# A change to a kernel

A Trainium2 kernel in raw Bass. Each change is traced through the code before it is run; then its result is given, and at the end why.

## The inputs

From the reference program:

~~~python
kernel_name = 'mk_flamingo_gated_d1_seqx_r4_57fc34'
~~~

The reference program's inputs, by name, type and shape:

~~~text
x: float32 [4, 512, 256]
ctx_2048: float32 [4, 512, 512]
mask_BxS2_ik0: int32 [4, 512]
g_xattn: float32 [1]
g_ffn: float32 [1]
L0_xattn_b: float32 [1]
L0_ffn_w_gate: int32 [768, 256]
L0_ffn_w_up: int32 [768, 256]
L0_ffn_w_down: int32 [256, 768]
~~~

## The kernel

This version passes the check below. Parts that the changes do not touch are left out, as marked.

~~~python
from contextlib import ExitStack
import concourse.bass as bass
from concourse import mybir
F32 = mybir.dt.float32
F16 = mybir.dt.float16
BF16 = mybir.dt.bfloat16
I32 = mybir.dt.int32
ALU = mybir.AluOpType
ACT = mybir.ActivationFunctionType
AX = mybir.AxisListType
P = 128
NH, DH = 8, 32
HG = P // DH
NG = NH // HG
NPART = 3
# ... lines 16 to 22 left out
SQUARES = 512
# ... lines 24 to 27 left out
WIDE = "wide_"
FILL_FROM = 1
ON_ACT = ((1, 1), (2, 0), (2, 1), (3, 0), (3, 1))
class Plan:
    def __init__(self, steps, n_early, early_banks, banks, emptied_by):
        self.emptied_by = emptied_by
        self.nth, self.of_kind, self.fill, self.who, self.rank = {}, {}, {}, [], []
        self.banks, self.before, last = [], [], {}
        for place, step in enumerate(steps):
# ... lines 37 to 41 left out
            if engine is not None:
                n = self.fill[step] = len(self.who)
                choice = early_banks if place < n_early else banks
                bank = choice[n % len(choice)]
# ... lines 46 to 50 left out
    def bank(self, step):
        return self.banks[self.fill[step]]
    def filled(self, step):
        return self.fill[step] + 1
    def emptied(self, step):
        n = self.fill[step]
        return self.emptied_by[self.who[n]], self.rank[n]
# ... lines 58 to 61 left out
        mine = [n for n, b in enumerate(self.banks) if b == bank]
# ... lines 63 to 65 left out
    if kind in ("mask_t", "k_stack", "flag_sum", "row_max", "attn_t", "k_block", "fill_t"):
        return "act" if kind == "k_stack" and step[1:] in ON_ACT else "dve"
    if kind in ("mask_rows", "max_t", "q_wide", "n_t"):
# ... lines 69 to 75 left out
def stats_of(which, r):
    first = r - r % 2
    return first if which == 1 and r in STATS_PAIRS.get((1, first), ()) else r
def halves_of(step):
    kind, which, r = step
# ... lines 81 to 83 left out
CODES = {"br": "bias_row", "mc": "mask_cast", "mt": "mask_t", "eb": "exp_bias", "fr": "fill_row", "ft": "fill_t",
         "wu": "warm_up", "wc": "w_cast", "wn": "w_turn", "sq": "squares", "ck": "check", "fs": "flag_sum",
         "ys": "y_scale", "sa": "stats1", "sb": "stats2", "na": "norm1", "nb": "norm2", "ha": "high1", "hb": "high2",
         "la": "low1", "lb": "low2", "du": "dup", "kp": "k_parts", "kr": "k_rest", "ks": "k_stack", "qs": "q_stack",
         "qn": "q_turn", "rm": "row_max", "mx": "max_t", "sc": "scores", "wo": "weigh_o", "wd": "weigh_d",
         "oc": "o_copy", "at": "attn_t", "nt": "n_t", "nn": "n_turn", "hi": "hidden", "pr": "product",
         "hs": "h_split", "do": "down", "fi": "finish", "jp": "jump"}
ORDER = {
    "sp": """
# ... lines 93 to 136 stand in the diff
    r, dot, i = (code[2:] or "0").partition(".")
    r, i = int(r), int(i or 0)
    b, half = divmod(r, 2)
    if name[-1] in "12" and name[:-1] in ("stats", "high", "low"):
        return name[:-1], int(name[-1]), r
    if name in ("q_stack", "attn_t"):
        return name, b, 2 * half + i
# ... lines 144 to 162 left out
def wide_steps(B, MT, NC):
    R = 2 * B
# ... lines 165 to 171 left out
        for half in range(2):
# ... lines 173 to 184 left out
def flamingo_block_kernel(nc, x, ctx, mask, g_xattn, g_ffn, attn_b, w_gate, w_up, w_down, out):
    B, S, D = x.shape
    SK = ctx.shape[1]
    HID = w_gate.shape[0]
    QT, NC, MT, KD = S // P, SK // P, HID // P, D // P
    LAST = NC - 1
    NT, R, SH = B * QT, 2 * B, S // 2
# ... lines 192 to 194 left out
    with stack:
        def sb(name, shape, dt):
            return stack.enter_context(nc.sbuf_tensor(name, shape, dt))
        def sem(name):
            return stack.enter_context(nc.semaphore(name))
        x_sb = sb("x_sb", [P, NT, D], F32)
        kv = sb("kv", [P, B, 2 * D], F32)
        kv_rest = sb("kv_rest", [P, LAST, 2 * D], F32)
        NLB = 4
        norm32 = sb("norm32", [P, NLB, 2, D], F32)
        norm16 = sb("norm16", [P, 2, 2, 2, D], F16)
        q_parts = sb("q_parts", [P, NLB, 2 * NH, 2, 2, DH], F16)
        k_parts = sb("k_parts", [P, 2, NH, 2, 2, DH], F16)
        q_stacks = sb("q_stacks", [P, B, QT, NH, P], F16)
# ... lines 209 to 215 stand in the diff
        w_d_t = sb("w_d_t", [P, KD, MT, P], F16)
        n_t16 = sb("n_t16", [P, 2, 2, 2 * KD, P], F16)
        NHB = 4
        tanh_h = sb("tanh_h", [P, 2, SH], F32)
# ... lines 220 to 231 stand in the diff
        neg_half = sb("neg_half", [P, 4], F32)
        gates = sb("gates", [P, 3], F32)
        tanh_g = sb("tanh_g", [P, 2], F32)
        y_scale = sb("y_scale", [P, 1], F32)
# ... lines 236 to 249 left out
        dump = kv_rest[:, 1:LAST, :].rearrange("p c d -> p (c d)").rearrange("p (b d) -> p b d", b=B)
        NZERO = B * NC + NSUMS
        checks = sb("checks", [P, NZERO + B], F32)
        verdict = sb("verdict", [1, 4], F32)
        wide_flag = sb("wide_flag", [1, 1], I32)
        max_c = sb("max_c", [P, QT, NH, NC], F32)
        neg_max = sb("neg_max", [P, QT, NH], F32)
# ... lines 257 to 263 stand in the diff
        neg_count = sb("neg_count", [1, NF], F32)
        share = sb("share", [1, NF], F32)
        fill_row = sb("fill_row", [P, NF, P], F16)
# ... lines 267 to 269 left out
        max_cols16 = sb("max_cols16", [P, QT, P], F16)
# ... lines 271 to 285 left out
        WORK, SCORES, O_BANK, HID_BANKS, Y_BANK = (0, 1), (2, 3), 4, (5, 6), 7
        def bank32(n):
            return ps[:, n, :]
# ... lines 289 to 294 left out
        def sums_at(wide):
            return bank32(HID_BANKS[0])[:, 0:SH] if wide else bank32(O_BANK)[:, SH:2 * SH]
        x_loaded = [sem(f"x_loaded{r}") for r in range(R)]
        kv_loaded = [sem(f"kv_loaded{b}") for b in range(B)]
        kv_rest_loaded = sem("kv_rest_loaded")
        mask_row_loaded, bias_row_ready = sem("mask_row_loaded"), sem("bias_row_ready")
        fill_row_ready = sem("fill_row_ready")
# ... lines 302 to 308 stand in the diff
        dve_done = sem("dve_done")
        mask_cast, bias_split = sem("mask_cast"), sem("bias_split")
        key_bias_ready, exp_bias_ready = sem("key_bias_ready"), sem("exp_bias_ready")
        checks_made, squares_summed = sem("checks_made"), sem("squares_summed")
        flag_ready = sem("flag_ready")
        k_high, k_low = sem("k_high"), sem("k_low")
        var_ready, rstd_ready = sem("var_ready"), sem("rstd_ready")
        normed1, normed2 = sem("normed1"), sem("normed2")
        norm_high, norm_low, q_doubled = sem("norm_high"), sem("norm_low"), sem("q_doubled")
        w_cast, w_wide_cast = sem("w_cast"), sem("w_wide_cast")
        work_filled = sem("work_filled")
# ... lines 320 to 330 stand in the diff
        stored = sem("stored")
        last_finished, last_stored = sem("last_finished"), sem("last_stored")
        narrow, steps, n_early = narrow_orders(NC)
        wide = wide_steps(B, MT, NC)
        plan = Plan(steps + wide, n_early, WORK + HID_BANKS, WORK, emptied_by)
# ... lines 336 to 338 left out
        def ln_slot(kind, which, r):
            pre = WIDE if kind.startswith(WIDE) else ""
            return norm_place[f"{pre}norm{which}", r] % NLB
        def norm_before(kind, which, r):
            pre = WIDE if kind.startswith(WIDE) else ""
# ... lines 344 to 352 left out
        def wait_norm_used(eng, kind, which, r):
            before = norm_before(kind, which, r)
# ... lines 355 to 361 left out
            elif w == 1:
                if (WIDE + "q_wide", p // 2, NG - 1) in plan.nth:
                    eng.wait_ge(work_filled, plan.filled((WIDE + "q_wide", p // 2, NG - 1)))
            else:
                eng.wait_ge(work_filled, plan.filled((WIDE + "n_t", p)))
# ... lines 367 to 381 left out
        def q_stack_out(step):
            _, b, qt = step
            return (q_stacks[:, b, qt, :, :],
                    bank16(plan.bank(step)).rearrange("p (h k) -> p h k", h=NH))
        def k_half_out(step):
            _, b, g = step
            return (k_stacks[:, b, g * HG:(g + 1) * HG, :],
                    bank32(plan.bank(step)).rearrange("p (h k) -> p h k", h=HG))
        def wide_weights_out(step):
            wh, part = divmod(step[1], 2)
            w, half = divmod(wh, 2)
            M2 = MT // 2
            got = bank32(plan.bank(step))[:, 0:M2 * P].rearrange("p (m k) -> p m k", m=M2)
# ... lines 395 to 406 left out
        def _(sp):
# ... lines 408 to 429 left out
            def run(steps):
                for step in steps:
# ... lines 432 to 456 left out
                    elif kind == "load":
# ... lines 458 to 460 left out
                        if b >= 1:
                            used = plan.nth[WIDE + "weigh_d", b - 1, 1, NG - 1, NC - 1]
                            sp.wait_ge(weighed, used + 1)
# ... lines 464 to 481 left out
            store_rows(R - 1, last_stored)
            sp.wait_ge(last_stored, 16)
            sp.wait_ge(stored, 16 * (R - 1))
# ... lines 485 to 505 stand in the diff
                for step in steps:
                    kind = step[0].removeprefix(WIDE)
                    if kind == "stats":
# ... lines 509 to 525 left out
                    elif kind == "norm2":
                        r = step[1]
                        slot = ln_slot(step[0], 2, r)
                        pre = step[0].replace("norm2", "stats")
                        pool.wait_ge(rstd_ready, plan.nth[pre, 2, r] + 1)
                        wait_norm_used(pool, step[0], 2, r)
                        for i in range(2):
                            ins = pool.tensor_scalar(norm32[:, slot, i, :], x_sb[:, 2 * r + i, :],
                                                     neg_mean[:, small(2, r), i:i + 1], rstd[:, small(2, r), i:i + 1],
                                                     ALU.add, ALU.mult)
# ... lines 536 to 538 left out
                        full, high, low = norm_parts(step)
                        pool.tensor_tensor(low, full, high, ALU.subtract).then_inc(norm_low, 1)
                    elif kind == "k_parts" and step[1]:
                        b = step[1]
# ... lines 543 to 554 stand in the diff
                        pool.wait_ge(h_high, n + 1)
                        pool.tensor_tensor(h16[:, r % 2, m, 1, :], h32[:, n % NHB, :], h16[:, r % 2, m, 0, :],
                                           ALU.subtract).then_inc(h_low, 1)
            mine = narrow["pool"]
# ... lines 559 to 567 left out
        def _(act):
            act.dma_start(mask_row[:, :, :], mask[:, LAST * P:SK].unsqueeze(0)).then_inc(mask_row_loaded, 16)
            act.dma_start(mask_raw[:, :], mask.rearrange("b (c k) -> (b c) k", k=P)).then_inc(mask_loaded, 16)
            act.wait_ge(pool_done, CONSTS)
            act.activation(max_sel16[:, :, :], head_rows[:, :].unsqueeze(2).to_broadcast((P, NH, P)), ACT.Copy
                           ).then_inc(selector_ready, 1)
            def run(steps):
                for step in steps:
                    kind, is_wide = step[0].removeprefix(WIDE), step[0].startswith(WIDE)
                    if kind == "high":
                        _, which, r = step
                        wait_normed(act, ("stats", which, r))
                        old = r - (NLB if which == 1 else 2)
                        if old >= 0:
                            if which == 2 and old in N_BY_DMA:
                                act.wait_ge(n_turned[old], 16)
                            elif which == 1 and old >= Q_BY_DMA:
                                act.wait_ge(q_turned[2 * old], 16)
                                act.wait_ge(q_turned[2 * old + 1], 16)
                            else:
                                act.wait_ge(work_filled, plan.filled(
                                    ("q_stack", old // 2, 2 * (old % 2) + 1) if which == 1 else ("n_t", old)))
                        full, high, _ = norm_parts(step)
                        act.activation(high, full, ACT.Copy).then_inc(norm_high, 1)
# ... lines 592 to 617 left out
                    elif kind == "squares":
# ... lines 619 to 621 left out
                        if i < NSUMS - 1:
                            w, part = divmod(i, MT * D // SQUARES)
# ... lines 624 to 633 left out
                    elif kind == "q_wide":
                        act.wait_ge(work_filled, plan.filled(step))
                        act.activation(q_wide[:, step[2], :], bank32(plan.bank(step)),
                                       ACT.Copy).then_inc(emptied_by["act"], 1)
                    elif kind == "max_t":
                        n = plan.nth[step]
                        act.wait_ge(work_filled, plan.filled(step))
                        if is_wide:
                            act.activation(max_rows[:, n % 2, :], bankb(plan.bank(step))[:, 0:SH],
                                           ACT.Copy).then_inc(emptied_by["act"], 1)
                        else:
                            act.activation(max_rows16[:, n % 2, :], bank16(plan.bank(step))[:, 0:SH],
                                           ACT.Copy).then_inc(emptied_by["act"], 1)
                    elif kind == "scores":
                        b, c, j = step[1], step[4], plan.nth[step]
                        act.wait_ge(scores_filled, j + 1)
                        act.wait_ge(key_bias_ready if is_wide else exp_bias_ready, 1)
                        if j >= NPB:
                            act.wait_ge(weighed, (j - NPB) // 2 + 1)
                        n = b * NC + c
# ... lines 654 to 683 stand in the diff
                        if r >= 2:
                            act.wait_ge(hid_filled, plan.nth[step[0].replace("n_t", "hidden"), r - 2, MT - 1] + 1)
                        if is_wide:
                            act.activation(n_t32[:, r % 2, :, :].rearrange("p k (t s) -> p k t s", t=2),
                                            bank32(plan.bank(step)).rearrange("p (k t s) -> p k t s", k=KD, t=2),
                                           ACT.Copy).then_inc(emptied_by["act"], 1)
                        else:
                            act.activation(n_t16[:, r % 2, :, :, :].rearrange("p t k s -> p k t s"),
                                            bank16(plan.bank(step)).rearrange("p (k t s) -> p k t s", k=2 * KD, t=2),
                                           ACT.Copy).then_inc(emptied_by["act"], 1)
# ... lines 694 to 700 left out
                    elif kind == "h_split":
                        _, r, m = step
# ... lines 703 to 706 left out
                        act.activation(h16[:, r % 2, m, 0, :], h32[:, n % NHB, :], ACT.Copy).then_inc(h_high, 1)
# ... lines 708 to 717 left out
        def _(dve):
            count = [0]
            def mine(ins):
                ins.then_inc(dve_done, 1)
                count[0] += 1
            def wait_mine():
                dve.wait_ge(dve_done, count[0])
# ... lines 725 to 763 left out
            def run(steps):
                for step in steps:
                    kind, is_wide = step[0].removeprefix(WIDE), step[0].startswith(WIDE)
                    if kind == "stats":
                        _, which, r = step
                        halves = halves_of(step)
                        if which == 1:
                            for h in halves:
# ... lines 772 to 778 stand in the diff
                        wait_mine()
                        for h in halves:
                            for i in range(2):
# ... lines 782 to 784 left out
                        if which == 2 or norm1_on_pool((step[0].replace("stats", "norm1"), r)):
                            mine(dve.tensor_scalar(neg_mean[:, at, :], mv[:, at, :, 0], -1.0, None, ALU.mult))
# ... lines 787 to 789 left out
                    elif kind == "norm1" and not norm1_on_pool(step):
                        r = step[1]
                        slot = ln_slot(step[0], 1, r)
                        dve.wait_ge(rstd_ready, plan.nth[step[0].replace("norm1", "stats"), 1, r] + 1)
# ... lines 794 to 796 left out
                        for i in range(2):
                            ins = dve.tensor_scalar(norm32[:, slot, i, :], x_sb[:, 2 * r + i, :],
                                                    mv[:, small(1, r), i, 0:1], rstd[:, small(1, r), i:i + 1],
                                                    ALU.subtract, ALU.mult)
                        ins.then_inc(normed1, 1)
                    elif kind == "dup":
                        r = step[1]
                        dve.wait_ge(norm_low, plan.nth["low", 1, r] + 1)
                        src, dst = (q_parts[:, r % NLB, :, a, :, :].rearrange("p h l d -> p h (l d)")
# ... lines 806 to 817 stand in the diff
                        mine(dve.reciprocal(share[:, :], neg_count[:, :]))
                        wait_mine()
                        dve.scalar_tensor_tensor(out=fill_row[0:1, :, :], in0=mask_row[:, FILL_FROM:B, :], scalar=1.0,
                                                 in1=share[:, :].unsqueeze(2).to_broadcast((1, NF, P)),
                                                 op0=ALU.subtract, op1=ALU.mult).then_inc(fill_row_ready, 1)
                    elif kind == "fill_t":
                        dve.wait_ge(work_filled, plan.filled(step))
                        dve.tensor_tensor(fillers[:, :, :],
                                          bank32(plan.bank(step))[:, 0:NF * P].rearrange("p (b k) -> p b k", b=NF),
                                          last_mask[:, FILL_FROM:B].unsqueeze(2).to_broadcast((P, NF, P)),
                                          ALU.mult).then_inc(emptied_by["dve"], 1)
# ... lines 829 to 842 left out
                    elif kind == "k_parts":
                        b = step[1]
                        dve.wait_ge(kv_loaded[b], 16)
                        full, high, _ = key_parts(b)
                        if b >= 2:
                            dve.wait_ge(work_filled, plan.filled(("k_stack", b - 2) if b - 2 < FILL_FROM else ("k_stack", b - 2, 1)))
# ... lines 849 to 891 left out
                    elif kind == "k_block":
                        _, b, c, g = step
# ... lines 894 to 898 left out
                        ins.then_inc(emptied_by["dve"], 1)
                    elif kind == "row_max":
                        _, b, c, qt, g = step
                        dve.wait_ge(work_filled, plan.filled(step))
                        h, first = 2 * b + qt // 2, qt % 2 == 0 and g == 0
# ... lines 904 to 908 left out
                        else:
                            if first and h == 0:
                                dve.wait_ge(zeros_written, 1)
                            if first and h >= 2:
                                dve.wait_ge(work_filled, plan.filled(("max_t", h - 2)))
                            dst = max_cols16[:, qt, g * HG:(g + 1) * HG]
                        dve.tensor_reduce(dst, bank32(plan.bank(step)).rearrange("p (h k) -> p h k", h=HG),
                                          AX.X, ALU.max, negate=not is_wide).then_inc(emptied_by["dve"], 1)
                    elif kind == "max_split":
# ... lines 918 to 920 left out
                        dve.wait_ge(*plan.emptied((row_max, b, LAST, 2 * (h % 2) + 1, NG - 1)))
                        before = plan.of_kind["max_t"][plan.nth[WIDE + "max_t", h] - 2]
                        dve.wait_ge(work_filled, plan.filled(before))
# ... lines 924 to 929 left out
                        wait_mine()
                        mine(dve.tensor_copy(max_parts[:, qts, 1, :], max_rest[:, qts, :]))
                        wait_mine()
# ... lines 933 to 953 stand in the diff
                        got = bank32(HID_BANKS[n % 2])
                        dve.wait_ge(tanh_done, n + 1)
                        mine(dve.scalar_tensor_tensor(out=gated[:, n % 2, :], in0=tanh_h[:, n % 2, :], scalar=1.0,
                                                      in1=got[:, 0:SH], op0=ALU.add, op1=ALU.mult))
                        wait_mine()
                        if is_wide:
# ... lines 960 to 966 left out
                        dve.scalar_tensor_tensor(out=dst, in0=got[:, SH:2 * SH],
                                                 scalar=0.5 * W_SCALE * W_SCALE * H_SHRINK, in1=gated[:, n % 2, :],
                                                 op0=ALU.mult, op1=ALU.mult).then_inc(h_made, 1)
# ... lines 970 to 993 left out
        def _(pe):
# ... lines 995 to 999 left out
            def open_work(step):
                last = plan.last_user(step)
# ... lines 1002 to 1004 left out
            def run(steps):
                for step in steps:
                    kind, is_wide = step[0].removeprefix(WIDE), step[0].startswith(WIDE)
                    of = lambda name: step[0].replace(kind, name)
# ... lines 1009 to 1029 left out
                    elif kind == "q_stack":
                        _, b, qt = step
# ... lines 1032 to 1061 left out
                    elif kind == "w_wide":
                        wh, part = divmod(step[1], 2)
                        w, half = divmod(wh, 2)
# ... lines 1065 to 1071 left out
                    elif kind == "q_wide":
                        _, b, g = step
# ... lines 1074 to 1080 left out
                    elif kind == "k_block":
                        _, b, c, g = step
# ... lines 1083 to 1087 left out
                    elif kind == "row_max":
                        _, b, c, qt, g = step
# ... lines 1090 to 1118 left out
                    elif kind == "max_t":
# ... lines 1120 to 1123 left out
                        else:
                            pe.wait_ge(*plan.emptied(("row_max", h // 2, LAST, 2 * (h % 2) + 1, NG - 1)))
# ... lines 1126 to 1131 left out
                        ins.then_inc(work_filled, 1)
                    elif kind == "scores":
                        _, b, half, g, c, pair = step
                        j = plan.nth[step]
                        if j == 0 or is_wide:
                            pe.wait_ge(selector_ready, 2 if is_wide else 1)
                        if j >= 2:
                            pe.wait_ge(exp_done, j - 1)
                        pe.wait_ge(*plan.emptied((of("max_t"), 2 * b + half)))
                        rows = plan.nth[of("max_t"), 2 * b + half] % 2
                        at = slice(half * SH, (half + 1) * SH)
                        for i in range(2):
# ... lines 1144 to 1151 left out
                            ins = pe.matmul(dst, (max_sel if is_wide else max_sel16)[:, h, :],
                                            (max_rows if is_wide else max_rows16)[:, rows, :], start=False, stop=True,
                                            skip_group_check=True)
                        ins.then_inc(scores_filled, 1)
                    elif kind in ("weigh_o", "weigh_d"):
                        _, b, half, g, c = step
                        values = kind == "weigh_o"
# ... lines 1159 to 1170 stand in the diff
                            pr = probs[:, (j0 + j // 2) % NPB, (j % 2) * SH:(j % 2 + 1) * SH]
                            if values:
                                ins = pe.matmul(bank32(O_BANK)[part, 0:SH],
                                                chunk_kv(b, c)[:, D + h * DH:D + (h + 1) * DH], pr,
# ... lines 1175 to 1194 stand in the diff
                    elif kind == "n_t":
                        r = step[1]
                        n = open_work(step)
                        if is_wide:
                            pe.wait_ge(normed2, plan.nth[of("norm2"), r] + 1)
# ... lines 1200 to 1213 left out
                        ins.then_inc(work_filled, 1)
                    elif kind == "hidden":
                        _, r, m = step
                        n = plan.nth[step]
                        if m == 0:
                            if not is_wide and r in N_BY_DMA:
                                pe.wait_ge(n_turned[r], 16)
                            else:
                                pe.wait_ge(*plan.emptied((of("n_t"), r)))
                            if r == 0:
                                if is_wide:
                                    for i in range(12):
                                        pe.wait_ge(*plan.emptied((of("w_wide"), i)))
                                    pe.wait_ge(o_copied, len(plan.of_kind["o_copy"]))
# ... lines 1228 to 1247 left out
                    elif kind == "down":
                        _, r, m = step
# ... lines 1250 to 1283 left out
_OUTS = [((4, 512, 256), 'float32')]
def kernel(**inputs):
# ... lines 1286 to 1300 left out
    got = tuple(r.results[0][f"out_{i}_dram"] for i in range(len(_OUTS)))
    return got[0]
~~~

## The check

Each version is built for the chip and then run in the instruction-level simulator with its race detector on. The run must end, and the outputs must be finite and agree with the reference within bounds. A version can fail by a data race, a semaphore race, a deadlock, NaN or inf, wrong values, a read of memory that it has not written, or a refusal by the build. The simulator fills memory that was never written with NaN and refuses most reads of bytes that still belong to an earlier tile.

## Change 1, to the kernel above

~~~diff
--- before.py
+++ after.py
@@ -93,44 +93,43 @@
         qn2 wn0 qn3 wn1 wn2 nn0 qn4 qn5 nn1 nn2 qn6 fi0 nn3 qn7 nn4 fi1 nn5 nn6 fi2 fi3 fi4 fi5 fi6 fi7""",
     "pe": """
         wu1 mt ft wu2 wu5 qs0.0 ks0 qs0.1 wu0 qs1.0 rm0.0 rm0.1 rm0.2 rm0.3 wu4 rm1.0 rm1.1 mx0 qs1.1 wu7 sc0.0 sc0.1
-        sc0.2 sc0.3 wo0.0 rm1.2 rm1.3 wo0.1 wd0.0 wd0.1 mx1 ks1.0 ks1.1 sc1.0 at0.0 at0.1 sc1.1 sc1.2 rm2.0 rm2.1 wo1.0
-        sc1.3 rm2.2 wu3 rm2.3 rm3.0 rm3.1 wo1.1 wd1.0 wd1.1 mx2 wu6 sc2.0 rm3.2 at1.0 sc2.1 rm3.3 at1.1 sc2.2 sc2.3
-        wo2.0 mx3 ks2.0 hi0.0 hi0.1 wo2.1 wd2.0 wd2.1 hi0.2 hi0.3 sc3.0 sc3.1 hi0.4 at2.0 hi0.5 at2.1 sc3.2 do0.0 hi1.0
-        hi1.1 wo3.0 sc3.3 ks2.1 hi1.2 rm4.0 rm4.1 hi1.3 wo3.1 wd3.0 wd3.1 hi1.4 rm4.2 do0.1 at3.0 hi1.5 rm4.3 do0.2
-        ks3.0 do0.3 mx4 do0.4 do0.5 sc4.0 at3.1 hi2.0 sc4.1 hi2.1 sc4.2 sc4.3 wo4.0 hi2.2 rm5.0 rm5.1 hi2.3 rm5.2 wo4.1
-        wd4.0 wd4.1 hi2.4 rm5.3 do1.0 do1.1 do1.2 at4.0 at4.1 hi2.5 mx5 hi3.0 ks3.1 sc5.0 hi3.1 sc5.1 do1.3 hi3.2 sc5.2
-        rm6.0 rm6.1 hi3.3 do1.4 do1.5 sc5.3 hi3.4 wo5.0 hi3.5 wo5.1 wd5.0 wd5.1 rm6.2 rm6.3 hi4.0 hi4.1 do2.0 do2.1
-        at5.0 mx6 hi4.2 sc6.0 sc6.1 rm7.0 rm7.1 hi4.3 hi4.4 at5.1 sc6.2 do2.2 rm7.2 rm7.3 do2.3 sc6.3 wo6.0 mx7 hi4.5
-        sc7.0 sc7.1 wo6.1 wd6.0 wd6.1 do2.4 sc7.2 sc7.3 at6.0 wo7.0 at6.1 do2.5 wo7.1 wd7.0 wd7.1 do3.0 fs hi5.0 hi5.1
-        at7.0 do3.1 at7.1 hi5.2 hi5.3 do3.2 do3.3 hi5.4 hi5.5 do3.4 do3.5 hi6.0 hi6.1 do4.0 do4.1 do4.2 hi6.2 hi6.3 nt7
-        do4.3 hi6.4 hi6.5 do4.4 do4.5 hi7.0 hi7.1 do5.0 do5.1 do5.2 hi7.2 do5.3 do5.4 do5.5 hi7.3 hi7.4 do6.0 do6.1
-        hi7.5 do6.2 do6.3 do6.4 do6.5 do7.0 do7.1 do7.2 do7.3 do7.4 do7.5""",
+        sc0.2 sc0.3 wo0.0 wd0.0 rm1.2 rm1.3 wo0.1 wd0.1 mx1 ks1.0 ks1.1 sc1.0 at0.0 at0.1 sc1.1 sc1.2 rm2.0 rm2.1
+        wo1.0 wd1.0 sc1.3 rm2.2 wu3 rm2.3 rm3.0 rm3.1 wo1.1 wd1.1 mx2 wu6 sc2.0 rm3.2 at1.0 sc2.1 rm3.3 at1.1 sc2.2
+        sc2.3 wo2.0 wd2.0 mx3 ks2.0 hi0.0 hi0.1 wo2.1 wd2.1 hi0.2 hi0.3 sc3.0 sc3.1 hi0.4 at2.0 hi0.5 at2.1 sc3.2
+        do0.0 hi1.0 hi1.1 wo3.0 wd3.0 sc3.3 ks2.1 hi1.2 rm4.0 rm4.1 hi1.3 wo3.1 wd3.1 hi1.4 rm4.2 do0.1 at3.0 hi1.5
+        rm4.3 do0.2 ks3.0 do0.3 mx4 do0.4 do0.5 sc4.0 at3.1 hi2.0 sc4.1 hi2.1 sc4.2 sc4.3 wo4.0 wd4.0 hi2.2 rm5.0
+        rm5.1 hi2.3 rm5.2 wo4.1 wd4.1 hi2.4 rm5.3 do1.0 do1.1 do1.2 at4.0 at4.1 hi2.5 mx5 hi3.0 ks3.1 sc5.0 hi3.1
+        sc5.1 do1.3 hi3.2 sc5.2 rm6.0 rm6.1 hi3.3 do1.4 do1.5 sc5.3 hi3.4 wo5.0 wd5.0 hi3.5 wo5.1 wd5.1 rm6.2 rm6.3
+        hi4.0 hi4.1 do2.0 do2.1 at5.0 mx6 hi4.2 sc6.0 sc6.1 rm7.0 rm7.1 hi4.3 hi4.4 at5.1 sc6.2 do2.2 rm7.2 rm7.3
+        do2.3 sc6.3 wo6.0 wd6.0 mx7 hi4.5 sc7.0 sc7.1 wo6.1 wd6.1 do2.4 sc7.2 sc7.3 at6.0 wo7.0 wd7.0 at6.1 do2.5
+        wo7.1 wd7.1 do3.0 fs hi5.0 hi5.1 at7.0 do3.1 at7.1 hi5.2 hi5.3 do3.2 do3.3 hi5.4 hi5.5 do3.4 do3.5 hi6.0 hi6.1
+        do4.0 do4.1 do4.2 hi6.2 hi6.3 nt7 do4.3 hi6.4 hi6.5 do4.4 do4.5 hi7.0 hi7.1 do5.0 do5.1 do5.2 hi7.2 do5.3
+        do5.4 do5.5 hi7.3 hi7.4 do6.0 do6.1 hi7.5 do6.2 do6.3 do6.4 do6.5 do7.0 do7.1 do7.2 do7.3 do7.4 do7.5""",
     "dve": """
         sa0 fr kp0 sa1 na0 mc na1 kr0 du0 br mt ft du1 ks0 kp1 sa2 rm0.0 rm0.1 rm0.2 rm0.3 sa4 rm1.0 eb kp2 rm1.1 du2
-        sa6 rm1.2 rm1.3 ks1.0 du3 at0.0 at0.1 rm2.0 sb0 kp3 rm2.1 rm2.2 rm2.3 du4 rm3.0 rm3.1 rm3.2 at1.0 rm3.3 at1.1
-        sb1 du5 pr0.0 pr0.1 pr0.2 pr0.3 pr0.4 pr0.5 at2.0 at2.1 pr1.0 pr1.1 sb2 rm4.0 rm4.1 pr1.2 pr1.3 rm4.2 at3.0
-        rm4.3 pr1.4 pr1.5 ys at3.1 fi0 sb3 pr2.0 du6 pr2.1 rm5.0 pr2.2 pr2.3 rm5.1 du7 rm5.2 rm5.3 pr2.4 at4.0 at4.1
-        pr2.5 pr3.0 sb4 pr3.1 pr3.2 pr3.3 fi1 rm6.0 rm6.1 pr3.4 pr3.5 rm6.2 rm6.3 pr4.0 pr4.1 ck at5.0 pr4.2 rm7.0
-        rm7.1 pr4.3 at5.1 rm7.2 rm7.3 sb5 pr4.4 pr4.5 at6.0 at6.1 fi2 sb6 fs pr5.0 pr5.1 at7.0 at7.1 pr5.2 pr5.3 sb7
-        pr5.4 pr5.5 fi3 pr6.0 pr6.1 pr6.2 pr6.3 pr6.4 pr6.5 fi4 pr7.0 pr7.1 pr7.2 fi5 pr7.3 pr7.4 pr7.5 fi6 jp fi7""",
+        sa6 rm1.2 rm1.3 ks1.0 du3 oc0.0 oc0.1 at0.0 at0.1 rm2.0 sb0 kp3 rm2.1 rm2.2 rm2.3 du4 rm3.0 rm3.1 rm3.2 oc1.0
+        oc1.1 at1.0 rm3.3 at1.1 sb1 du5 pr0.0 pr0.1 pr0.2 pr0.3 pr0.4 pr0.5 oc2.0 oc2.1 at2.0 at2.1 pr1.0 pr1.1 sb2
+        rm4.0 rm4.1 pr1.2 pr1.3 rm4.2 oc3.0 oc3.1 at3.0 rm4.3 pr1.4 pr1.5 ys at3.1 fi0 sb3 pr2.0 du6 pr2.1 rm5.0 pr2.2
+        pr2.3 rm5.1 du7 rm5.2 rm5.3 pr2.4 oc4.0 oc4.1 at4.0 at4.1 pr2.5 pr3.0 sb4 pr3.1 pr3.2 pr3.3 fi1 rm6.0 rm6.1
+        pr3.4 pr3.5 rm6.2 rm6.3 pr4.0 pr4.1 ck oc5.0 oc5.1 at5.0 pr4.2 rm7.0 rm7.1 pr4.3 at5.1 rm7.2 rm7.3 sb5 pr4.4
+        pr4.5 oc6.0 oc6.1 at6.0 at6.1 fi2 sb6 fs pr5.0 pr5.1 oc7.0 oc7.1 at7.0 at7.1 pr5.2 pr5.3 sb7 pr5.4 pr5.5 fi3
+        pr6.0 pr6.1 pr6.2 pr6.3 pr6.4 pr6.5 fi4 pr7.0 pr7.1 pr7.2 fi5 pr7.3 pr7.4 pr7.5 fi6 jp fi7""",
     "act": """
-        ha0 ha1 qs0.0 qs0.1 qs1.0 wc0 ha2 wc1 mx0 qs1.1 sc0.0 sc0.1 sc0.2 ha3 sc0.3 oc0.0 ha4 wc2 mx1 oc0.1 sc1.0 ks1.1
-        sq0 sc1.1 sq1 sc1.2 sc1.3 oc1.0 sq2 ha5 hb0 mx2 oc1.1 sc2.0 ha6 sc2.1 sq3 oc2.0 mx3 sc2.2 sc2.3 hi0.0 ks2.0
-        hi0.1 ha7 hb1 hi0.2 hs0.0 hs0.1 hi0.3 oc2.1 sc3.0 hs0.2 hi0.4 hi0.5 sc3.1 hs0.3 hs0.4 hs0.5 hi1.0 hi1.1 sc3.2
-        ks2.1 sc3.3 hs1.0 oc3.0 hi1.2 hs1.1 hi1.3 sq4 hb2 hs1.2 oc3.1 sq5 hi1.4 hs1.3 hi1.5 ks3.0 mx4 sc4.0 hi2.0 sc4.1
-        sq6 sc4.2 hi2.1 hs1.4 sc4.3 hs1.5 oc4.0 hi2.2 hb3 hs2.0 hi2.3 oc4.1 hs2.1 hs2.2 hs2.3 hi2.4 hs2.4 hi2.5 mx5
-        hi3.0 sc5.0 hi3.1 ks3.1 hs2.5 sc5.1 hs3.0 hi3.2 sc5.2 hb4 sq7 hi3.3 sc5.3 hi3.4 hs3.1 oc5.0 sq8 hi3.5 sq9 hs3.2
-        hs3.3 hs3.4 oc5.1 hs3.5 hi4.0 hi4.1 mx6 hs4.0 hi4.2 sc6.0 sc6.1 hi4.3 hs4.1 sc6.2 sc6.3 hi4.4 mx7 oc6.0 hs4.2
-        sc7.0 hi4.5 sc7.1 hb5 oc6.1 hs4.3 sc7.2 sc7.3 oc7.0 hs4.4 hs4.5 oc7.1 hi5.0 hi5.1 hb6 hi5.2 hi5.3 hs5.0 hs5.1
-        hi5.4 hs5.2 hi5.5 hs5.3 hi6.0 hs5.4 hi6.1 hb7 hs5.5 hi6.2 hs6.0 hi6.3 hs6.1 nt7 hi6.4 hs6.2 hi6.5 hs6.3 hs6.4
-        hi7.0 hs6.5 hs7.0 hi7.1 hi7.2 hi7.3 hi7.4 hs7.1 hs7.2 hs7.3 hi7.5 hs7.4 hs7.5""",
+        ha0 ha1 qs0.0 qs0.1 qs1.0 wc0 ha2 wc1 mx0 qs1.1 sc0.0 sc0.1 sc0.2 ha3 sc0.3 ha4 wc2 mx1 sc1.0 ks1.1 sq0 sc1.1
+        sq1 sc1.2 sc1.3 sq2 ha5 hb0 mx2 sc2.0 ha6 sc2.1 sq3 mx3 sc2.2 sc2.3 hi0.0 ks2.0 hi0.1 ha7 hb1 hi0.2 hs0.0
+        hs0.1 hi0.3 sc3.0 hs0.2 hi0.4 hi0.5 sc3.1 hs0.3 hs0.4 hs0.5 hi1.0 hi1.1 sc3.2 ks2.1 sc3.3 hs1.0 hi1.2 hs1.1
+        hi1.3 sq4 hb2 hs1.2 sq5 hi1.4 hs1.3 hi1.5 ks3.0 mx4 sc4.0 hi2.0 sc4.1 sq6 sc4.2 hi2.1 hs1.4 sc4.3 hs1.5 hi2.2
+        hb3 hs2.0 hi2.3 hs2.1 hs2.2 hs2.3 hi2.4 hs2.4 hi2.5 mx5 hi3.0 sc5.0 hi3.1 ks3.1 hs2.5 sc5.1 hs3.0 hi3.2 sc5.2
+        hb4 sq7 hi3.3 sc5.3 hi3.4 hs3.1 sq8 hi3.5 sq9 hs3.2 hs3.3 hs3.4 hs3.5 hi4.0 hi4.1 mx6 hs4.0 hi4.2 sc6.0 sc6.1
+        hi4.3 hs4.1 sc6.2 sc6.3 hi4.4 mx7 hs4.2 sc7.0 hi4.5 sc7.1 hb5 hs4.3 sc7.2 sc7.3 hs4.4 hs4.5 hi5.0 hi5.1 hb6
+        hi5.2 hi5.3 hs5.0 hs5.1 hi5.4 hs5.2 hi5.5 hs5.3 hi6.0 hs5.4 hi6.1 hb7 hs5.5 hi6.2 hs6.0 hi6.3 hs6.1 nt7 hi6.4
+        hs6.2 hi6.5 hs6.3 hs6.4 hi7.0 hs6.5 hs7.0 hi7.1 hi7.2 hi7.3 hi7.4 hs7.1 hs7.2 hs7.3 hi7.5 hs7.4 hs7.5""",
     "pool": """
-        sa0 sa1 la0 la1 sa2 na2 kp1 na3 la2 sa4 na4 la3 sa6 la4 at0.0 at0.1 na5 sb0 nb0 na6 lb0 kp2 la5 at1.0 at1.1
-        na7 sb1 nb1 lb1 la6 hs0.0 hs0.1 kp3 hs0.2 hs0.3 at2.0 hs0.4 at2.1 hs0.5 sb2 nb2 lb2 hs1.0 at3.0 hs1.1 hs1.2
-        hs1.3 la7 at3.1 sb3 nb3 hs1.4 hs1.5 lb3 hs2.0 hs2.1 hs2.2 hs2.3 hs2.4 at4.0 at4.1 sb4 nb4 hs2.5 lb4 hs3.0
-        hs3.1 hs3.2 hs3.3 hs3.4 at5.0 hs3.5 hs4.0 hs4.1 at5.1 sb5 nb5 lb5 hs4.2 hs4.3 at6.0 at6.1 hs4.4 sb6 nb6 hs4.5
-        lb6 at7.0 at7.1 hs5.0 hs5.1 sb7 hs5.2 hs5.3 nb7 hs5.4 lb7 hs5.5 hs6.0 hs6.1 hs6.2 hs6.3 hs6.4 hs6.5 hs7.0
-        hs7.1 hs7.2 hs7.3 hs7.4 hs7.5""",
+        sa0 sa1 la0 la1 sa2 na2 kp1 na3 la2 sa4 na4 la3 sa6 la4 na5 sb0 nb0 na6 lb0 kp2 la5 na7 sb1 nb1 lb1 la6 hs0.0
+        hs0.1 kp3 hs0.2 hs0.3 hs0.4 hs0.5 sb2 nb2 lb2 hs1.0 hs1.1 hs1.2 hs1.3 la7 sb3 nb3 hs1.4 hs1.5 lb3 hs2.0 hs2.1
+        hs2.2 hs2.3 hs2.4 sb4 nb4 hs2.5 lb4 hs3.0 hs3.1 hs3.2 hs3.3 hs3.4 hs3.5 hs4.0 hs4.1 sb5 nb5 lb5 hs4.2 hs4.3
+        hs4.4 sb6 nb6 hs4.5 lb6 hs5.0 hs5.1 sb7 hs5.2 hs5.3 nb7 hs5.4 lb7 hs5.5 hs6.0 hs6.1 hs6.2 hs6.3 hs6.4 hs6.5
+        hs7.0 hs7.1 hs7.2 hs7.3 hs7.4 hs7.5""",
 }
 def step_of(code, c):
     name = CODES[code[:2]]
@@ -209,7 +208,7 @@
         k_stacks = sb("k_stacks", [P, B, NH, P], F16)
         NPB = 8
         probs = sb("probs", [P, NPB, 2 * SH], F32)
-        o_sb = sb("o_sb", [P, 2, NG + 1, SH], F32)
+        o_sb = sb("o_sb", [P, 2, NG, SH], F32)
         w_raw = sb("w_raw", [P, 3, MT * D], I32)
         w16 = sb("w16", [P, 3, MT * D], F16)
         w_gu_t = sb("w_gu_t", [P, 2, MT, KD, P], F16)
@@ -220,12 +219,10 @@
         gated = sb("gated", [P, 2, SH], F32)
         h32 = sb("h32", [P, NHB, SH], F32)
         h16 = sb("h16", [P, 2, MT, 2, SH], F16)
-        attn = sb("attn", [P, 2, D], F32)
         ident32 = sb("ident32", [P, P], F32)
         ident16 = sb("ident16", [P, P], F16)
         identb = sb("identb", [P, P], BF16)
-        ones32 = sb("ones32", [P, 1], F32)
-        sum_cols = sb("sum_cols", [P, NG, DH], F32)
+        ones32 = sb("ones32", [P, DH], F32)
         head_rows = sb("head_rows", [P, NH], BF16)
         max_sel = sb("max_sel", [P, NH, P], BF16)
         ones_b = sb("ones_b", [P, P], BF16)
@@ -257,7 +254,7 @@
         max_rest = sb("max_rest", [P, QT, NH], F32)
         max_cols = sb("max_cols", [P, QT, P], BF16)
         max_rows = sb("max_rows", [P, 2, SH], BF16)
-        recip = sb("recip", [P, 2, NH], F32)
+        recip = sb("recip", [P, 2, SH], F32)
         mask_row = sb("mask_row", [1, B, P], I32)
         bias_row = sb("bias_row", [P, FILL_FROM, P], BF16)
         NF = B - FILL_FROM
@@ -302,7 +299,7 @@
         mask_loaded, gates_loaded = sem("mask_loaded"), sem("gates_loaded")
         w_loaded = [sem(f"w_loaded{i}") for i in range(3)]
         pool_done = sem("pool_done")
-        CONSTS = 15 + NPART
+        CONSTS = 13 + NPART
         selector_ready = sem("selector_ready")
         zeros_written = sem("zeros_written")
         tanh_ready = sem("tanh_ready")
@@ -320,11 +317,10 @@
         emptied_by = {"dve": sem("work_emptied_dve"), "act": sem("work_emptied_act")}
         max_split = sem("max_split")
         scores_filled, exp_done = sem("scores_filled"), sem("exp_done")
-        o_summed, weighed, o_copied = sem("o_summed"), sem("weighed"), sem("o_copied")
+        weighed, summed_inverse, o_copied = sem("weighed"), sem("summed_inverse"), sem("o_copied")
         q_turned = {t: sem(f"q_turned{t}") for t in range(2 * Q_BY_DMA, 2 * R)}
         n_turned = {r: sem(f"n_turned{r}") for r in N_BY_DMA}
         w_turned = [sem(f"w_turned{i}") for i in range(3)]
-        x1_ready = sem("x1_ready")
         hid_filled, tanh_done, h_made = sem("hid_filled"), sem("tanh_done"), sem("h_made")
         h_high, h_low, down_done = sem("h_high"), sem("h_low"), sem("down_done")
         y_read = sem("y_read")
@@ -485,21 +481,19 @@
         @block.gpsimd
         def _(pool):
             pool.memset(ones_b[:, :], 1.0).then_inc(pool_done, 1)
-            for m in (bias_row[:, :, :], fill_row[:, :, :], ident32[:, :], ident16[:, :], identb[:, :], sum_cols[:, :, :]):
+            for m in (bias_row[:, :, :], fill_row[:, :, :], ident32[:, :], ident16[:, :], identb[:, :]):
                 pool.memset(m, 0.0).then_inc(pool_done, 1)
             pool.memset(neg_half[:, :], -0.5).then_inc(pool_done, 1)
             pool.memset(ones32[:, :], 1.0).then_inc(pool_done, 1)
             pool.memset(ones16[:, :], 1.0).then_inc(pool_done, 1)
             pool.memset(head_rows[:, :], 0.0).then_inc(pool_done, 1)
-            pool.wait_ge(pool_done, 11)
+            pool.wait_ge(pool_done, 10)
             for m in (ident32, ident16, identb):
                 pool.affine_select(out=m[:, :], in_=m[:, :], compare_op=ALU.not_equal, fill=1.0, base=0,
                                    pattern=[[-1, P]], channel_multiplier=1).then_inc(pool_done, 1)
-            pool.affine_select(out=sum_cols[:, :, :], in_=sum_cols[:, :, :], compare_op=ALU.not_equal, fill=1.0,
-                               base=0, pattern=[[-1, NG], [1, DH]], channel_multiplier=0).then_inc(pool_done, 1)
             for part in range(NPART):
                 if part:
-                    pool.wait_ge(pool_done, 15 + part)
+                    pool.wait_ge(pool_done, 13 + part)
                 pool.affine_select(out=head_rows[:, :], in_=head_rows[:, :], compare_op=ALU.not_equal, fill=1.0,
                                    base=-NH * part, pattern=[[-1, NH]], channel_multiplier=1).then_inc(pool_done, 1)
             def run(steps):
@@ -543,12 +537,6 @@
                         pool.wait_ge(k_high, b + 1)
                         full, high, low = key_parts(b)
                         pool.tensor_tensor(low, full, high, ALU.subtract).then_inc(k_low, 1)
-                    elif kind == "attn_t":
-                        n = plan.nth[step]
-                        t = step[1] * QT + step[2]
-                        pool.wait_ge(*plan.emptied(step))
-                        pool.tensor_tensor(x_sb[:, t, :], x_sb[:, t, :], attn[:, n % 2, :],
-                                           ALU.add).then_inc(x1_ready, 1)
                     elif kind == "h_split":
                         _, r, m = step
                         n = r * MT + m
@@ -654,30 +642,6 @@
                         act.activation(probs[:, j % NPB, :], bank32(SCORES[j % 2]), ACT.Exp,
                                        bias=key_bias[:, n:n + 1] if is_wide else exp_bias[:, b:b + 1]
                                        ).then_inc(exp_done, 1)
-                    elif kind == "o_copy":
-                        _, b, half, g = step
-                        n = plan.nth[step]
-                        act.wait_ge(o_summed, n + 1)
-                        if n >= 2 * NG and g == 0:
-                            pb, ph = plan.of_kind["o_copy"][n - 2 * NG][1:3]
-                            pre = plan.of_kind["o_copy"][n - 2 * NG][0].replace("o_copy", "attn_t")
-                            if (pre, pb, 2 * ph + 1) in plan.nth:
-                                act.wait_ge(work_filled, plan.filled((pre, pb, 2 * ph + 1)))
-                        buf = (n // NG) % 2
-                        if g < NG - 1:
-                            act.activation(o_sb[:, buf, g, :], bank32(O_BANK)[:, 0:SH], ACT.Copy
-                                           ).then_inc(o_copied, 1)
-                        else:
-                            last = (step[0].replace("o_copy", "weigh_d"), b, half, g, LAST)
-                            act.wait_ge(weighed, plan.nth[last] + 1)
-                            if is_wide:
-                                act.activation(o_sb[:, buf, NG, :], sums_at(True), ACT.Copy)
-                                act.activation(o_sb[:, buf, g, :], bank32(O_BANK)[:, 0:SH], ACT.Copy
-                                               ).then_inc(o_copied, 1)
-                            else:
-                                act.activation(o_sb[:, buf, g:g + 2, :],
-                                               bank32(O_BANK).rearrange("p (g s) -> p g s", g=2), ACT.Copy
-                                               ).then_inc(o_copied, 1)
                     elif kind == "n_t":
                         r = step[1]
                         act.wait_ge(work_filled, plan.filled(step))
@@ -772,7 +736,7 @@
                                 dve.wait_ge(x_loaded[h], 32 if is_wide else 16)
                         else:
                             attn_t = (step[0].replace("stats", "attn_t"), r // 2, 2 * (r % 2) + 1)
-                            dve.wait_ge(x1_ready, plan.nth[attn_t] + 1)
+                            dve.wait_ge(*plan.emptied(attn_t))
                         for h in halves:
                             for i in range(2):
                                 mine(dve.bn_stats(stats[:, small(which, h), i, :], x_sb[:, 2 * h + i, :]))
@@ -806,12 +770,12 @@
                                     for a in range(2))
                         dve.tensor_copy(dst, src).then_inc(q_doubled, 1)
                     elif kind == "bias_row":
-                        dve.wait_ge(pool_done, 11)
+                        dve.wait_ge(pool_done, 10)
                         dve.wait_ge(mask_row_loaded, 16)
                         dve.tensor_scalar(bias_row[0:1, :, :], mask_row[:, 0:FILL_FROM, :], -SHUT_OUT, SHUT_OUT, ALU.mult, ALU.add
                                           ).then_inc(bias_row_ready, 1)
                     elif kind == "fill_row":
-                        dve.wait_ge(pool_done, 11)
+                        dve.wait_ge(pool_done, 10)
                         dve.wait_ge(mask_row_loaded, 16)
                         mine(dve.tensor_reduce(neg_count[:, :], mask_row[:, FILL_FROM:B, :], AX.X, ALU.add, negate=True))
                         wait_mine()
@@ -933,21 +897,25 @@
                         dve.tensor_tensor(max_parts[:, qts, 2, :], max_rest[:, qts, :], max_parts[:, qts, 1, :],
                                           ALU.subtract).then_inc(max_split, 1)
                     elif kind == "attn_t":
+                        t = step[1] * QT + step[2]
+                        dve.wait_ge(work_filled, plan.filled(step))
+                        if plan.nth[step] == 0:
+                            dve.wait_ge(tanh_ready, 1)
+                        dve.scalar_tensor_tensor(out=x_sb[:, t, :], in0=bank32(plan.bank(step))[:, 0:D],
+                                                 scalar=tanh_g[:, 0:1], in1=x_sb[:, t, :],
+                                                 op0=ALU.mult, op1=ALU.add).then_inc(emptied_by["dve"], 1)
+                    elif kind == "o_copy":
+                        _, b, half, g = step
                         n = plan.nth[step]
-                        got = bank32(plan.bank(step))
-                        dve.wait_ge(work_filled, plan.filled(step))
-                        if n == 0:
-                            dve.wait_ge(tanh_ready, 1)
-                        if n >= 2:
-                            dve.wait_ge(x1_ready, n - 1)
-                        sums = got[:, NG * P:(NG + 1) * P].rearrange("p (j d) -> p d j", d=DH)[:, 0:NG, :]
-                        mine(dve.reciprocal(recip[:, n % 2, :].rearrange("p (g j) -> p g j", g=NG), sums))
-                        wait_mine()
-                        dve.scalar_tensor_tensor(
-                            out=attn[:, n % 2, :].rearrange("p (h d) -> p h d", d=DH),
-                            in0=got[:, 0:NG * P].rearrange("p (h d) -> p h d", d=DH), scalar=tanh_g[:, 0:1],
-                            in1=recip[:, n % 2, :].unsqueeze(2).to_broadcast((P, NH, DH)),
-                            op0=ALU.mult, op1=ALU.mult).then_inc(emptied_by["dve"], 1)
+                        dve.wait_ge(weighed, plan.nth[step[0].replace("o_copy", "weigh_d"), b, half, g, LAST] + 1)
+                        dve.reciprocal(recip[:, n % 2, :], sums_at(is_wide)).then_inc(summed_inverse, 1)
+                        if n >= 2 * NG:
+                            o_step, pb, ph, _ = plan.of_kind["o_copy"][n - 2 * NG]
+                            old = (o_step.replace("o_copy", "attn_t"), pb, 2 * ph + 1)
+                            dve.wait_ge(work_filled, plan.filled(old))
+                        dve.wait_ge(summed_inverse, n + 1)
+                        dve.tensor_tensor(o_sb[:, (n // NG) % 2, g, :], bank32(O_BANK)[:, 0:SH], recip[:, n % 2, :],
+                                          ALU.mult).then_inc(o_copied, 1)
                     elif kind == "product":
                         _, r, m = step
                         n = plan.nth[step]
@@ -1159,12 +1127,9 @@
                         first, last = not is_wide or c == 0, c == LAST
                         j0 = plan.nth[of("scores"), b, half, g, c, 0]
                         pe.wait_ge(exp_done, j0 + 2)
-                        if first or not values:
-                            before = plan.nth[of("o_copy"), b, half, g]
-                            if values and before:
-                                pe.wait_ge(o_copied, before)
-                            if not values and before > g:
-                                pe.wait_ge(o_copied, before - g)
+                        before = plan.nth[of("o_copy"), b, half, g]
+                        if first and before:
+                            pe.wait_ge(o_copied, before)
                         for j in range(HG):
                             h = g * HG + j
                             part = slice(j * DH, (j + 1) * DH)
@@ -1175,20 +1140,18 @@
                                                 start=first, stop=last, tile_position=(0, j * DH),
                                                 skip_group_check=True)
                             else:
-                                ins = pe.matmul(sums_at(is_wide)[part, :], sum_cols[:, g, :], pr,
-                                                start=(is_wide and g == 0 and c == 0), stop=(last and g == NG - 1),
+                                ins = pe.matmul(sums_at(is_wide)[part, :], ones32[:, :], pr,
+                                                start=(is_wide and first), stop=last,
                                                 tile_position=(0, j * DH), skip_group_check=True)
                         if not values:
                             ins.then_inc(weighed, 1)
-                        elif last:
-                            ins.then_inc(o_summed, 1)
                     elif kind == "attn_t":
                         _, b, qt = step
                         n = open_work(step)
                         copied = plan.nth[of("o_copy"), b, qt // 2, NG - 1]
                         pe.wait_ge(o_copied, copied + 1)
                         at = slice((qt % 2) * P, (qt % 2 + 1) * P)
-                        for g in range(NG + 1):
+                        for g in range(NG):
                             ins = pe.transpose(bank32(n)[:, g * P:(g + 1) * P],
                                                o_sb[:, (copied // NG) % 2, g, at], ident32[:, :])
                         ins.then_inc(work_filled, 1)
~~~

### Trace

1. Hunks in order.
   - ORDER: on PE each `wd` moves next to its `wo`. The `oc` steps leave ACT and enter DVE's list. `at` leaves the pool list.
   - `o_sb` loses its third plane. `attn` and `sum_cols` go. `ones32` becomes [P, DH] and `recip` becomes [P, 2, SH].
   - CONSTS becomes 13 + NPART, and the `pool_done` waits change from 11 to 10.
   - Semaphores `o_summed` and `x1_ready` go, and `summed_inverse` arrives.
   - Pool `attn_t` and ACT `o_copy` are removed. DVE `attn_t` now adds into `x_sb`. DVE `o_copy` divides by the sums.
   - DVE `stats` (which 2) waits on `emptied(attn_t)`.
   - PE: `weigh_o` and `weigh_d` share one `o_copied` wait. The sums matmul uses `ones32`. `attn_t` does NG transposes.

2. Pool constants. Memsets: ones_b 1, five in the loop make 6, neg_half 7, ones32 8, ones16 9, head_rows 10. `wait_ge(pool_done, 10)` needs all of them. The three identity selects reach 13. Part 0 of head_rows makes 14, part 1 waits 14, part 2 waits 15, and the total is 16 = 13 + 3. DVE's `wait_ge(pool_done, 10)` covers the bias_row and fill_row memsets. The count is consistent.

3. Space per partition. `recip` goes from 64 B to 2048 B and `ones32` from 4 B to 128 B. `o_sb` drops 2048 B, `attn` 2048 B and `sum_cols` 256 B. The total shrinks.

4. Does the narrow sums matmul start cleanly with `start=(is_wide and first)`, which is False there? `weigh_o` starts with `start=first`, True in narrow, at `tile_position=(0, j * DH)` for j = 0..3, so it touches all four quadrants of bank 4. The Trainium skill's PSUM page says a first matmul clears the bits of the whole 2 KiB bank on the quadrants written. The following `wd` into columns SH:2*SH therefore overwrites. For g = 1, `wo` clears again and `wd` overwrites again. The values are one group's sums, broadcast over 32 rows by `ones32`, the same layout as `weigh_o`. In wide, sums go to bank 5 with start at c = 0. The arithmetic holds.

5. New DVE operands. `reciprocal` reads one PSUM input. `tensor_tensor` reads bank 4 and SBUF `recip`, so one PSUM input. `attn_t` reads one PSUM input and `x_sb`. All are legal on VectorE.

6. Can `recip[n % 2]` be overwritten too early? Reciprocal n waits `weighed` for its `weigh_d`, which on PE follows `wait_ge(o_copied, before)` with before = n, so the multiply n-1 is done. Reading its own reciprocal is covered by `dve.wait_ge(summed_inverse, n + 1)`.

7. `o_sb` reuse: for n >= 4 the copy waits `work_filled` for the old `attn_t` with qt 2*ph+1. PE runs qt 2*ph before it and matmuls complete in order, so both transposes have read the buffer.

8. Removed waits. `x1_ready` ordered the pool's add before `stats`; `dve.wait_ge(*plan.emptied(attn_t))` now does so, since the add itself carries `emptied_by["dve"]`. `o_summed` is replaced by `weighed`, whose `wd` follows `wo` on PE. The DVE order of emptying steps keeps its relative order, since only `oc` codes are inserted.

9. Do the DVE placements of `oc` agree with PE's order, now that `o_copy` is on the queue that also empties work banks? First trip. PE's list runs `wo0.0 wd0.0 rm1.2 rm1.3 wo0.1 wd0.1 mx1 ks1.0 ks1.1`. For `wo0.1`, g = 1, `before = plan.nth[of("o_copy"), b, half, g]` = 1, and `if first and before: pe.wait_ge(o_copied, before)` waits for one increment. The only increment site is the multiply in DVE's `o_copy`, so `oc0.0` must run. DVE's list runs `rm1.2 rm1.3 ks1.0 du3 oc0.0 oc0.1 at0.0`, with `ks1.0` ahead of `oc0.0`.

10. Does `ks1.0` on DVE really need PE? (1, 0) is not in `ON_ACT`, so DVE empties it. DVE's own k_stack branch is in left-out lines, but the step reads what PE puts in a work bank. PE issues `ks1.0` only after `wo0.1`. Taking DVE's branch to wait for that fill, the cycle is: PE stands at `wo0.1` for `o_copied >= 1`; DVE stands at `ks1.0` for PE's later fill.

11. A printed wait gives the same cycle without that branch. Middle trip, `oc1`: PE runs `rm3.0 rm3.1 wo1.1 wd1.1 mx2 wu6 sc2.0 rm3.2`. `wo1.1` has before = 3, so it needs `oc1.0`. DVE runs `rm3.0 rm3.1 rm3.2 oc1.0 oc1.1`. Its `row_max` branch has `dve.wait_ge(work_filled, plan.filled(step))` for `rm3.2`, a fill PE issues after `wo1.1`. PE waits for DVE and DVE for PE.

12. Could an earlier increment meet `o_copied >= 3`? Only `oc0.0` and `oc0.1` precede, giving 2. Before the change ACT had `oc1.0` ahead of `sq2 ha5 hb0 mx2`, on a queue not blocked by `rm3.2`, and PE's `wo1.1` was satisfied there. The move to DVE removed that freedom.

13. Later trips. `oc2`: DVE places `pr0.0` to `pr0.5` before `oc2.0`, while PE places `hi0.2` to `hi0.5` after `wo2.1`, which needs `oc2.0`. Same shape. Last trip, `oc7`: PE runs `wo7.0 wd7.0 at6.1 do2.5 wo7.1 wd7.1 do3.0 fs hi5.0`. DVE has `fs pr5.0 pr5.1` before `oc7.0`, and `fs` on PE follows `wo7.1`, so it too is crossed.

14. `flag_sum` may use `ones32` with its new width; those lines are left out and carry no weight here.

15. Weighing. Arithmetic, written bits, space, constants and buffer reuse close. The queue orders do not: each engine follows its ORDER list, and PE's second `wo` of a half needs an `oc` that DVE lists behind work PE fills later. It needs no special timing and is met in the first half, or at `rm3.2` on printed waits alone. Only a reordering inside the left-out `narrow_orders` could undo it, and nothing printed shows one. The forecast is a deadlock.

Verdict before the run: it deadlocks (chance of passing: 4 in 100).

### Result

The version deadlocked.

~~~text
DeadlockException: Deadlock detected!
simulate(): machine quiescent with 29 timeline(s) still parked — deadlock:
  core 0 I-1914: parked on SemWait { wait: SyncWait { sync_type: semaphore, id: 144, ant_name: Some("work_filled"), wait_mode: sem_ge_imm, wait_value: Some(18), wait_reg: None }, receive_overhead_ns: 7 }
  core 0 I-258: parked on SemWait { wait: SyncWait { sync_type: semaphore, id: 135, ant_name: Some("var_ready"), wait_mode: sem_ge_imm, wait_value: Some(6), wait_reg: None }, receive_overhead_ns: 35 }
  core 0 I-3740: parked on SemWait { wait: SyncWait { sync_type: semaphore, id: 152, ant_name: Some("o_copied"), wait_mode: sem_ge_imm, wait_value: Some(1), wait_reg: None }, receive_overhead_ns: 29 }
[cut]
~~~

## Trying a fix

Steps 9 and 10 found it: `o_copied` value 1 is PE at `wo0.1`; `work_filled` value 18 fits DVE at `ks1.0`. A repair lists each `oc` before work PE fills after that half's second `wo`. Halves 1 to 5 and 7 need it too. The message is cut.

~~~diff
--- before.py
+++ after.py
@@ -108,10 +108,10 @@
     "dve": """
         sa0 fr kp0 sa1 na0 mc na1 kr0 du0 br mt ft du1 ks0 kp1 sa2 rm0.0 rm0.1 rm0.2 rm0.3 sa4 rm1.0 eb kp2 rm1.1 du2
-        sa6 rm1.2 rm1.3 ks1.0 du3 oc0.0 oc0.1 at0.0 at0.1 rm2.0 sb0 kp3 rm2.1 rm2.2 rm2.3 du4 rm3.0 rm3.1 rm3.2 oc1.0
-        oc1.1 at1.0 rm3.3 at1.1 sb1 du5 pr0.0 pr0.1 pr0.2 pr0.3 pr0.4 pr0.5 oc2.0 oc2.1 at2.0 at2.1 pr1.0 pr1.1 sb2
-        rm4.0 rm4.1 pr1.2 pr1.3 rm4.2 oc3.0 oc3.1 at3.0 rm4.3 pr1.4 pr1.5 ys at3.1 fi0 sb3 pr2.0 du6 pr2.1 rm5.0 pr2.2
-        pr2.3 rm5.1 du7 rm5.2 rm5.3 pr2.4 oc4.0 oc4.1 at4.0 at4.1 pr2.5 pr3.0 sb4 pr3.1 pr3.2 pr3.3 fi1 rm6.0 rm6.1
-        pr3.4 pr3.5 rm6.2 rm6.3 pr4.0 pr4.1 ck oc5.0 oc5.1 at5.0 pr4.2 rm7.0 rm7.1 pr4.3 at5.1 rm7.2 rm7.3 sb5 pr4.4
-        pr4.5 oc6.0 oc6.1 at6.0 at6.1 fi2 sb6 fs pr5.0 pr5.1 oc7.0 oc7.1 at7.0 at7.1 pr5.2 pr5.3 sb7 pr5.4 pr5.5 fi3
+        sa6 rm1.2 rm1.3 oc0.0 oc0.1 ks1.0 du3 at0.0 at0.1 rm2.0 sb0 kp3 rm2.1 rm2.2 rm2.3 du4 rm3.0 rm3.1 oc1.0 oc1.1
+        rm3.2 at1.0 rm3.3 at1.1 sb1 du5 pr0.0 pr0.1 oc2.0 oc2.1 pr0.2 pr0.3 pr0.4 pr0.5 at2.0 at2.1 pr1.0 pr1.1 sb2
+        rm4.0 rm4.1 pr1.2 pr1.3 oc3.0 oc3.1 rm4.2 at3.0 rm4.3 pr1.4 pr1.5 ys at3.1 fi0 sb3 pr2.0 du6 pr2.1 rm5.0 pr2.2
+        pr2.3 rm5.1 du7 rm5.2 oc4.0 oc4.1 rm5.3 pr2.4 at4.0 at4.1 pr2.5 pr3.0 sb4 pr3.1 pr3.2 pr3.3 fi1 rm6.0 rm6.1
+        pr3.4 pr3.5 oc5.0 oc5.1 rm6.2 rm6.3 pr4.0 pr4.1 ck at5.0 pr4.2 rm7.0 rm7.1 pr4.3 at5.1 rm7.2 rm7.3 sb5 pr4.4
+        pr4.5 oc6.0 oc6.1 at6.0 at6.1 fi2 sb6 oc7.0 oc7.1 fs pr5.0 pr5.1 at7.0 at7.1 pr5.2 pr5.3 sb7 pr5.4 pr5.5 fi3
         pr6.0 pr6.1 pr6.2 pr6.3 pr6.4 pr6.5 fi4 pr7.0 pr7.1 pr7.2 fi5 pr7.3 pr7.4 pr7.5 fi6 jp fi7""",
     "act": """
~~~

For each half, every DVE step ahead of its `oc` pair uses work PE issues before the second `wo`, and the next PE-fed step is filled after the second `wd`. The pair still precedes `at`, and the order of emptying steps is unchanged, so the ranks hold. DVE now waits inside the pair while other engines may need it; the printed lists show no such cycle. Left-out waits, or a fault the deadlock hid, remain the risk. Chance of passing: 83 in 100.

The patched version passed the check.

The pass confirms that moving the `oc` codes forward cures the deadlock; it was not run on a chip. No half's move was run alone. "A repair lists each `oc`" is too strong: the second `wo` needs only the first code, since `before` is 1 at `wo0.1`; `oc0.1` could follow `ks1.0`, ahead of `at0.0`. The patch gives up no part of the change, but has DVE wait for both sums before that next step.

## Why change 1 failed

The rule comes from the code: each engine runs its ORDER list in order, so a wait can be met only by an increment whose engine can reach it without a step that stands behind that wait. Before the change ACT held the `oc` codes: `oc0.0` stood ahead of `mx1`, which PE fills after `wo0.1`.

A chip would hang too: these are plain semaphore waits in fixed streams, and the Trainium skill's page on hangs lists unsatisfiable waits as a cause. Not run on a chip.

The trace in hindsight. The forecast was right, by the real cause; steps 9 and 10 decided it.

Step 15 is false in "PE's second `wo` of a half needs an `oc` that DVE lists behind work PE fills later" as a rule for every half. For half 6, DVE has `pr4.4 pr4.5 oc6.0`, and PE issues `hi4.5` before `wo6.1`. The other halves are crossed.

Step 10 rested on DVE's left-out `k_stack` branch. With the warm-ups not counted, `ks1.0` is the eighteenth fill in PE's list, so the wait at 18 is the wait for it. The deadlock, and the pass after a change of order alone, settle step 15's doubt about `narrow_orders`: it did not undo the crossing. The later crossings of steps 11 and 13 were never reached in the failing run; the patched version removes them. Step 14 rested on left-out lines.

To carry over. When a step moves to another engine's in-order list, check for each wait that needs its increment that the new list places the step before any step that needs, directly or through another engine, work the waiting engine issues only after that wait.
